# A change to a kernel

A Trainium2 kernel in raw Bass for eight cores. Each change is traced through the code before it is run; then its result is given, and at the end why.

## The inputs

From the reference program:

~~~python
kernel_name = 'mk_macaron_d1_jaxref_1024_d0da2c'
~~~

The reference program's inputs, by name, type and shape, before any split over the cores:

~~~text
L0_attn_hidden_states: float32 [8, 4096, 1024]
L0_attn_w_q: float32 [1024, 1024]
L0_attn_w_k: float32 [1024, 1024]
L0_attn_w_v: float32 [1024, 1024]
L0_attn_w_o: float32 [1024, 1024]
L0_attn_gate: float32 [1]
L0_attn_memory: float32 [1024, 1024]
L0_attn_memory_norm: float32 [1024]
L0_ffn_cn_w1: float32 [1024, 1024]
L0_ffn_cn_b1: float32 [1024]
L0_ffn_cn_w2: float32 [1024, 512]
L0_ffn_cn_b2: float32 [512]
L0_ffn_cn_w3: float32 [512, 256]
L0_ffn_cn_b3: float32 [256]
L0_ffn_cn_w4: float32 [256, 1]
L0_ffn_cn_b4: float32 [1]
L0_ffn_gc_w1: float32 [1024, 512]
L0_ffn_gc_b1: float32 [512]
L0_ffn_gc_w2: float32 [512, 256]
L0_ffn_gc_b2: float32 [256]
L0_ffn_gc_w3: float32 [256, 1]
L0_ffn_gc_b3: float32 [1]
L0_ffn_adaptive_range: float32 [1]
~~~

## The kernel

This version passes the check below. Parts that the changes do not touch are left out, as marked.

~~~python
import numpy as np
from contextlib import ExitStack
import concourse.bass as bass
import concourse.mybir as mybir
from concourse.bass_utils import run_bass_kernel_spmd
F32 = mybir.dt.float32
BF16 = mybir.dt.bfloat16
AF = mybir.ActivationFunctionType
ALU = mybir.AluOpType
AX = mybir.AxisListType
D = 1024
SEQ = 4096
DT = 8
T = 512
NB = SEQ // T
NTT = 4
LN_EPS = 1e-5
EPS = 1e-6
P_B1, P_B2, P_B3, P_GB1, P_GB2, P_MN, P_W4, P_GW3 = 0, 8, 12, 14, 18, 20, 28, 30
# ... lines 20 to 25 left out
FILL_FIRST = [(0, 0, 0), (2, 2, 5), (2, 3, 0)]
FOLD_ONLY = [(1, 1, 3), (1, 1, 3), (3, 3, 0)]
FOLD_MORE = [(3, 2, 0), (3, 2, 0), (3, 3, 0)]
VALUES = [(1, 1, 1), (1, 1, 1), (1, 1, 0)]
# ... lines 30 to 35 stand in the diff
P_SUMS = {4 * b + 7: b for b in range(2, NB - 1)}
P_LAST = 10
QK_ORDER = ["qk"] + ["kq"] * (NB - 1)
def qk_index(which, b, et):
# ... lines 40 to 42 left out
def part(table, k, place, first=0):
    first += sum(sum(f) for f in table[:k]) + sum(table[k][:place])
# ... lines 45 to 65 left out
    def up(self, key, by=1):
        self.n += by
        self.counts[key] = self.n
        return self.sem, by
    def at(self, key):
        if self.final:
            return self.sem, self.counts[key]
        return self.sem, self.counts.get(key, 1)
    def now(self):
        return self.sem, self.n
class Banks:
# ... lines 77 to 80 left out
    def take(self, key):
        self.slots[key] = (self.n % 8, self.n // 8)
        self.n += 1
        return self.slots[key]
    def at(self, key):
        if self.final:
            return self.slots[key]
        return self.slots.get(key, (0, 0))
# ... lines 89 to 92 left out
def emit(plan, final):
# ... lines 94 to 96 left out
    def din(name, shape):
        return nc.dram_tensor(name, shape, F32, kind="ExternalInput").ap()
# ... lines 99 to 115 left out
    x1_d = nc.dram_tensor("x1_d", [SEQ, D], F32, kind="Internal").ap()
    x2_d = nc.dram_tensor("x2_d", [SEQ, D], F32, kind="Internal").ap()
    top = [1152]
    def sb(name, shape, dt, off=None):
        n = int(np.prod(shape[1:])) * (4 if dt == F32 else 2)
        if off is None:
            off = top[0]
            top[0] += -(-n // 32) * 32
        return nc.alloc_sbuf_tensor_at(name, shape, dt, offset=off), off
    w1, _ = sb("w1", [128, DT, D], BF16)
    w2, _ = sb("w2", [128, DT, 512], BF16)
    w3, _ = sb("w3", [128, 4, 256], BF16)
    w4r, _ = sb("w4r", [128, 2, 128], BF16)
    gw3r, _ = sb("gw3r", [128, 2, 128], BF16)
    wq_sb, xa = sb("wq_sb", [128, DT, D], BF16)
    wk_sb, _ = sb("wk_sb", [128, DT, D], BF16)
    wvo, _ = sb("wvo", [128, DT, D], BF16)
    wmo, xa3 = sb("wmo", [128, DT, D], BF16)
    x0_ring, _ = sb("x0_ring", [128, 8, D], F32, xa + 16384)
    wv_st, _ = sb("wv_st", [128, DT, D], BF16, xa)
    wo_st, _ = sb("wo_st", [128, DT, D], BF16, xa + 16384)
    mem_st, _ = sb("mem_st", [128, DT, D], BF16, xa)
    gw1a, _ = sb("gw1a", [128, DT, 512], BF16, xa)
    gw2a, _ = sb("gw2a", [128, 4, 256], BF16, xa + 8192)
    u_x, _ = sb("u_x", [128, DT, T], BF16, xa3)
    v_x, _ = sb("v_x", [128, DT, T], BF16, xa3 + 8192)
    gw1c, _ = sb("gw1c", [128, DT, 512], BF16, xa + 16384)
    gw2c, _ = sb("gw2c", [128, 4, 256], BF16, xa + 16384 + 8192)
    s_f, sf = sb("s_f", [128, DT, D], F32)
    s_bf, sbf = sb("s_bf", [128, DT, D], BF16)
    u_a, _ = sb("u_a", [128, 2, DT, T], BF16, sf)
    v_a, _ = sb("v_a", [128, 2, DT, T], BF16, sf + 16384)
    u_c, _ = sb("u_c", [128, 2, DT, T], BF16, sf)
    v_c, _ = sb("v_c", [128, 2, DT, T], BF16, sf + 16384)
    p1_a, _ = sb("p1_a", [128, DT, T], BF16, sbf)
    h1_a, _ = sb("h1_a", [128, DT, T], BF16, sbf + 8192)
    p1_c, _ = sb("p1_c", [128, DT, T], BF16, sbf)
    h1_c, _ = sb("h1_c", [128, DT, T], BF16, sbf + 8192)
    xt, _ = sb("xt", [128, 2, DT, T], BF16)
    xr, xro = sb("xr", [128, 4, D], F32)
    xtok, _ = sb("xtok", [128, NTT, D], BF16)
    xtok_b, _ = sb("xtok_b", [128, NTT, D], BF16, xro)
    r0 = top[0]
    top[0] += 40960
    ffn = {}
    for ph in "AC":
        ffn[ph] = dict(
            w1n=sb("w1n_" + ph, [128, 4, D], BF16, r0 if ph == "A" else xa)[0],
            h2=sb("h2_" + ph, [128, 4, T], BF16, r0 + 16384)[0],
            h3=sb("h3_" + ph, [128, 2, T], BF16, r0 + 20480)[0],
            ctr=sb("ctr_" + ph, [128, 12, 32], F32, r0 + 22528)[0],
            kt=sb("kt_" + ph, [128, 2, T], F32, r0 + 32768 if ph == "A" else xa + 8192)[0],
            xs=sb("xs_" + ph, [128, 4, T], BF16, r0 + 36864 if ph == "A" else xa + 12288)[0],
            cbf=sb("cbf_" + ph, [128, T], BF16, r0 + 30720)[0],
            th=sb("th_" + ph, [128, 3, T], F32, r0 + 24576)[0])
    tq_a, _ = sb("tq_a", [128, 2, D], F32, r0 + 8192)
    tq_7, _ = sb("tq_7", [128, NTT, D], F32, sf)
# ... lines 173 to 178 stand in the diff
    sq, _ = sb("sq", [128, DT, T], BF16, r0 + 24576)
    a_t, _ = sb("a_t", [128, 1280], BF16, r0 + 32768)
    ebuf, _ = sb("ebuf", [128, 2, T], BF16, r0 + 36864)
    zmn, _ = sb("zmn", [128, DT, 2], BF16, r0 + 38912)
    A_OFF = [0, 512, 896, 1152]
    idb, _ = sb("idb", [128, 128], BF16)
    mask, _ = sb("mask", [128, T], BF16)
    onesz, _ = sb("onesz", [128, 128], BF16)
    pack, _ = sb("pack", [128, P_N], F32)
    ones32, _ = sb("ones32", [128, 128], F32, r0 + 24576)
    iota_a, _ = sb("iota_a", [128, 128], F32, r0 + 28672)
    iota_b, _ = sb("iota_b", [128, 128], F32, r0 + 29696)
    half, _ = sb("half", [128, 2], F32)
    misc, _ = sb("misc", [128, 16], F32)
    b4h, gb3h, kap, ar7 = (misc[:, i:i + 1] for i in range(4))
    tg, omg, gact, mnp = (misc[:, i:i + 1] for i in range(4, 8))
    c0 = {"A": misc[:, 8:9], "C": misc[:, 9:10]}
    gtan = {"A": misc[:, 10:11], "C": misc[:, 11:12]}
    gsig, actv = misc[:, 12:13], misc[:, 13:14]
    bnq, _ = sb("bnq", [128, 2, NTT, 4, 6], F32)
    mv, _ = sb("mv", [128, 2, NTT, 2], F32)
    st_r, _ = sb("st_r", [128, 32], F32)
    st_nm, _ = sb("st_nm", [128, 32], F32)
    st_nmr, _ = sb("st_nmr", [128, 32], F32)
    st_hr, _ = sb("st_hr", [128, 32], F32)
    st_ir, _ = sb("st_ir", [128, 32], F32, r0 + 24064)
    st_q, _ = sb("st_q", [128, 32], F32, r0 + 24192)
    st_mup, _ = sb("st_mup", [128, 32], F32, r0 + 24320)
    tmp, _ = sb("tmp", [128, 12, 4], F32)
    qsum, _ = sb("qsum", [128, NTT, 4], F32)
    ck, _ = sb("ck", [128, 3, NTT], F32, r0 + 24448)
    tk, _ = sb("tk", [128, 2, 8, NTT], F32)
    rlm, _ = sb("rlm", [128, 2, 2, NTT], F32, r0 + 35840)
    macc, _ = sb("macc", [128, DT, NB], F32)
    msum, _ = sb("msum", [128, DT], F32, r0 + 31744)
    m_bf, _ = sb("m_bf", [128, DT], BF16, r0 + 31776)
    h1g, _ = sb("h1g", [128, 4], BF16, r0 + 31808)
    h2g, _ = sb("h2g", [128, 2], BF16, r0 + 31840)
    zacc, _ = sb("zacc", [128, DT], F32, r0 + 35904)
    zf, _ = sb("zf", [128, DT], F32, r0 + 35936)
    assert top[0] <= 229344, top[0]
    ps = nc.alloc_psum_tensor("ps", [128, 8, 512], F32)
    def sem(name):
        return st.enter_context(nc.semaphore(name))
    def sig(name):
        return Signal(sem(name), plan.setdefault(name, {}), final)
    bank_full = [sem(f"bank_full{i}") for i in range(8)]
    bank_free = [sem(f"bank_free{i}") for i in range(8)]
    banks = Banks(plan.setdefault("banks", {}), final)
    const_ld = sig("const_ld")
    x0_ld = [sig(f"x0_ld{i}") for i in range(8)]
    xr_ld = [sig(f"xr_ld{i}") for i in range(4)]
    xr_st = [sig(f"xr_st{i}") for i in range(4)]
    xt_ld = [sig(f"xt_ld{i}") for i in range(2)]
    xn1_st = [sig(f"xn1_st{i}") for i in range(8)]
    xn2_st = [sig(f"xn2_st{i}") for i in range(4)]
    xn3_st = [sig(f"xn3_st{i}") for i in range(4)]
    sk_st = sig("sk_st")
# ... lines 237 to 254 left out
    mul_ok = sig("mul_ok")
    pre_ok = sig("pre_ok")
    turn_ok = sig("turn_ok")
    h1_ok = sig("h1_ok")
    ctr_ok = sig("ctr_ok")
    tok_ok = sig("tok_ok")
    norm_ok = sig("norm_ok")
    x_ok = sig("x_ok")
    xs_ok = sig("xs_ok")
    tq_ok = sig("tq_ok")
    zinit_ok = sig("zinit_ok")
    msum_ok = sig("msum_ok")
    c0_ok = sig("c0_ok")
    e_ok = sig("e_ok")
# ... lines 269 to 274 stand in the diff
        return tq_7[:, tt, :] if b == NB - 1 else tq_a[:, tt % 2, :]
    def uv_buffers(ph, b):
        return ffn[ph]["u"][SLOT[ph][b]], ffn[ph]["v"][SLOT[ph][b]]
    def xtok_tile(ph, b, tt):
        return (xtok_b if ph == "P" and b % 2 == 1 else xtok)[:, tt, :]
    def xt_item(ph, b):
# ... lines 281 to 286 stand in the diff
        bk, use = banks.at(key)
        return bank_full[bk], use + 1
    def freed_at(key):
        bk, use = banks.at(key)
        return bank_free[bk], use + 1
    def tensor_program(te):
        def take(key):
            bk, use = banks.take(key)
            if use:
                te.wait_ge(bank_free[bk], use)
            return bk
        def transposes(ph, b):
            for bk2 in range(4):
# ... lines 300 to 309 left out
                i.then_inc(bank_full[bk], 1)
# ... lines 311 to 334 left out
        def layer2(ph, b, k):
            bks = [take(("L2", ph, b, k, et)) for et in range(4)]
# ... lines 337 to 347 left out
        def layer3(ph, b, k):
            bks = [take(("L3", ph, b, k, et)) for et in range(2)]
# ... lines 350 to 387 left out
        def fold_group(which, g):
            src = wv_st if which == "v" else mem_st
# ... lines 390 to 455 left out
        def memory_out(b, tt, eh):
# ... lines 457 to 466 left out
            i.then_inc(bank_full[bk], 1)
        def local_out(b, tt, eh):
# ... lines 469 to 482 left out
            i.then_inc(bank_full[bk], 1)
        def state_group(b, g):
# ... lines 485 to 492 left out
            i.then_inc(bank_full[bk], 1)
        def filler(ph, b, k, place):
            for kind, which, g in fillers(ph, b, k, place):
                if kind == "UV":
                    uv_group(ph, which, g)
                elif kind == "F":
# ... lines 499 to 501 left out
        def cycle(ph, b, k):
            layer2(ph, b, k)
            filler(ph, b, k, 0)
            layer3(ph, b, k)
# ... lines 506 to 511 stand in the diff
                  start=True, stop=True).then_inc(bank_full[bk], 1)
        transposes("P", 0)
        token_sums("P", 0)
# ... lines 515 to 563 left out
                    state_group(b, g)
        for g in range(NG):
            uv_group("C", 0, g)
            if g == 11:
# ... lines 568 to 576 stand in the diff
            if ph == "A" and b > 0:
                s.wait_ge(*xn2_st[tt].at(b - 1))
            elif ph == "A":
                s.wait_ge(*xn1_st[tt].at(4 * (NB - 2) + tt))
                s.wait_ge(*full_at(("M", "P", NB - 2)))
            elif ph == "B":
                s.wait_ge(*(xn3_st[tt].at(b - 1) if b > 0 else xn2_st[tt].at(NB - 1)))
                if b > 0 and tt == 0:
                    s.wait_ge(*full_at(("M", "B", b - 1)))
            elif b >= 2:
                s.wait_ge(*full_at(("M", "P", b - 2)))
                if b >= 4:
                    s.wait_ge(*xn1_st[i % 8].at(i - 8))
            if ph == "P":
                s.wait_ge(*x0_ld[i % 8].at(i))
                s.wait_ge(*stat_ok.at(i // 2))
                src, scale, bias = x0_ring[:, i % 8, :], st_r[:, i:i + 1], st_nmr[:, i:i + 1]
            elif ph == "A":
                s.wait_ge(*norm_ok.at(b))
                s.wait_ge(*x_ok.at((ph, i)))
                src, scale, bias = (xr[:, tt, :], tk[:, b % 2, 5, tt:tt + 1],
                                    tk[:, b % 2, 6, tt:tt + 1])
            else:
                s.wait_ge(*nrm_ok.at((b, tt)))
                src, scale, bias = xr[:, tt, :], st_r[:, i:i + 1], st_nmr[:, i:i + 1]
            s.activation(out=xtok_tile(ph, b, tt), in_=src, func=AF.Identity, scale=scale,
                         bias=bias).then_inc(*xn_ok.up((ph, b, tt)))
        def transposed(b):
            for bk2 in range(2):
                bk, use = banks.at(("T", "P", b, bk2))
                s.wait_ge(bank_full[bk], use + 1)
                s.activation(out=pair(xt[:, b], bk2),
                             in_=ps[:, bk, :].bitcast(BF16).rearrange("p (a t) -> p a t", a=2),
                             func=AF.Copy).then_inc(bank_free[bk], 1)
# ... lines 611 to 622 left out
        def spread(ph, b, tt):
            x, t, sc = xr[:, tt, :], spread_buffer(ph, b, tt), tk[:, b % 2]
            s.wait_ge(*tok_ok.at((ph, b)))
            s.wait_ge(*xr_ld[tt].at(xr_item(ph, 4 * b + tt)))
            if ph == "A" and b < NB - 1:
                if 4 * b + tt >= 2:
                    s.wait_ge(*x_ok.at((ph, 4 * b + tt - 2)))
            elif ph == "C" and b > 0:
                s.wait_ge(*x_ok.at((ph, 4 * b + tt - 4)))
            for q, src, m, a in ((0, 2, 1, 3), (1, 3, 2, 4), (2, 0, 2, 4), (3, 1, 1, 3)):
                i = s.activation(out=t[:, q * 256:(q + 1) * 256],
                                 in_=x[:, src * 256:(src + 1) * 256], func=AF.Identity,
                                 scale=sc[:, m, tt:tt + 1], bias=sc[:, a, tt:tt + 1])
            i.then_inc(*tq_ok.up((ph, b, tt)))
        def gelu1(ph, b, k, p):
            if k == 0:
                s.wait_ge(*freed_at(("UV", ph, b, 3 * (2 * p + 1) + 1)))
                src = pair(uv_buffers(ph, b)[0], p)
            else:
                s.wait_ge(*pre_ok.at((ph, b, k, p)))
                src = pair(ffn[ph]["p1"], p)
# ... lines 644 to 647 left out
        def gelu2(ph, b, k):
            for et in range(4):
                bk, use = banks.at(("L2", ph, b, k, et))
                s.wait_ge(bank_full[bk], use + 1)
                s.activation(out=ffn[ph]["h2"][:, et, :], in_=ps[:, bk, :], func=AF.Gelu,
                             bias=pack[:, P_B2 + et:P_B2 + et + 1]).then_inc(bank_free[bk], 1)
        def gelu3(ph, b, k):
            for et in range(2):
                bk, use = banks.at(("L3", ph, b, k, et))
                s.wait_ge(bank_full[bk], use + 1)
                s.activation(out=ffn[ph]["h3"][:, et, :], in_=ps[:, bk, :], func=AF.Gelu,
                             bias=pack[:, P_B3 + et:P_B3 + et + 1]).then_inc(bank_free[bk], 1)
        def tanh4(ph, b, k):
# ... lines 661 to 664 left out
            s.activation(out=ffn[ph]["th"][:, k, :], in_=ps[:, bk, :], func=AF.Tanh, scale=0.5,
                         bias=b4h).then_inc(bank_free[bk], 1)
        def gnet(ph, layer):
            bk, use = banks.at(("G", ph, layer))
            s.wait_ge(bank_full[bk], use + 1)
            if layer == 1:
                for et in range(4):
                    i = s.activation(out=h1g[:, et:et + 1], in_=ps[:, bk, et:et + 1], func=AF.Gelu,
                                     bias=pack[:, P_GB1 + et:P_GB1 + et + 1])
            elif layer == 2:
                for et in range(2):
                    i = s.activation(out=h2g[:, et:et + 1], in_=ps[:, bk, et:et + 1], func=AF.Gelu,
                                     bias=pack[:, P_GB2 + et:P_GB2 + et + 1])
            else:
                i = s.activation(out=gtan[ph], in_=ps[:, bk, 0:1], func=AF.Tanh, scale=0.5,
                                 bias=gb3h)
            i.then_inc(bank_free[bk], 1)
        def fold_group(which, g):
# ... lines 683 to 685 left out
            s.wait_ge(bank_full[bk], use + 1)
            dst = wvo if which == "v" else wmo
            s.activation(out=dst[:, g // 2, 0:T], in_=ps[:, bk, :],
                         func=AF.Copy).then_inc(bank_free[bk], 1)
        def value_group(b, g):
            bk, use = banks.at(("VO", b, g))
            s.wait_ge(bank_full[bk], use + 1)
            s.activation(out=v_sb[:, g // 2, (g % 2) * T:(g % 2 + 1) * T], in_=ps[:, bk, :],
                         func=AF.Copy).then_inc(bank_free[bk], 1)
# ... lines 695 to 702 left out
        def cycle(ph, b, k):
# ... lines 704 to 725 left out
            if b > 0 and k < 2:
                spread(ph, b - 1, 2 * k)
            if b > 0 and k == 2:
# ... lines 729 to 734 stand in the diff
            if n >= 2:
                s.wait_ge(*freed_at(qk_key(n - 2)))
            s.wait_ge(bank_full[bk], use + 1)
            s.activation(out=ebuf[:, n % 2, :], in_=ps[:, bk, :],
                         func=AF.Exp).then_inc(*e_ok.up(n))
        def state_group(b, g):
            dt, eh = g // 2, g % 2
            s.wait_ge(*freed_at(("S", b, g)))
            if b > 0 and g == 0:
                s.wait_ge(*full_at(("PL", b, NTT - 1, 1)))
# ... lines 745 to 747 left out
        s.wait_ge(*const_ld.at("pack"))
        s.activation(out=tg, in_=pack[:, P_GATE:P_GATE + 1], func=AF.Tanh,
                     scale=0.5).then_inc(*gate_ok.up("gate"))
        for tt in range(NTT):
# ... lines 752 to 769 left out
        for tt in range(1, NTT):
# ... lines 771 to 782 left out
        for b in range(NB):
# ... lines 784 to 801 left out
            for tt in range(3):
                normalize("B", b, tt)
        k_group("C", 0, 0)
        k_group("C", 0, 3)
        normalize("B", NB - 1, 3)
        nc.scalar.preload_act_table_set("gelu_and_others")
        for g in range(6, NG):
            k_group("C", 0, g)
            if g in (13, 16, 19):
# ... lines 811 to 821 stand in the diff
            v.wait_ge(*dve_seq.now())
        def statistics(ph, b, tt):
            if tt == 0 and b >= 2:
                v.wait_ge(*stat2_ok.at((ph, b - 2)))
            elif tt == 0 and ph == "B":
                v.wait_ge(*stat2_ok.at(("P", NB - 2 + b)))
            if ph == "P":
                v.wait_ge(*x0_ld[(4 * b + tt) % 8].at(4 * b + tt))
                src = x0_ring[:, (4 * b + tt) % 8, :]
            else:
                v.wait_ge(*freed_at(("PL", b, tt, 1)))
                src = xr[:, tt, :]
# ... lines 834 to 838 left out
        def transposed(b):
            for bk2 in range(2, 4):
                bk, use = banks.at(("T", "P", b, bk2))
                v.wait_ge(bank_full[bk], use + 1)
                v.tensor_copy(out=pair(xt[:, b], bk2),
                              in_=ps[:, bk, :].bitcast(BF16).rearrange("p (a t) -> p a t", a=2)
                              ).then_inc(bank_free[bk], 1)
        def uv_group(ph, b, g):
# ... lines 847 to 849 left out
            u, vv = uv_buffers(ph, b)
            bk, use = banks.at(("UV", ph, b, g))
            v.wait_ge(*freed_at(("UV", ph, b, 3 * et)))
            v.wait_ge(bank_full[bk], use + 1)
            if which == 1:
                v.scalar_tensor_tensor(out=u[:, et, :], in0=ps[:, bk, :],
                                       scalar=pack[:, P_B1 + et:P_B1 + et + 1],
                                       in1=ffn[ph]["kt"][:, et % 2, :], op0=ALU.add,
                                       op1=ALU.add).then_inc(bank_free[bk], 1)
            else:
                v.tensor_tensor(out=vv[:, et, :], in0=ffn[ph]["kt"][:, et % 2, :],
                                in1=ps[:, bk, :], op=ALU.subtract).then_inc(bank_free[bk], 1)
# ... lines 862 to 907 left out
        def token_couplings(ph, b):
            v.wait_ge(*freed_at(("L4", ph, b, 2)))
            if b > 0:
                v.wait_ge(*tok_ok.at((ph, b - 1)))
            rows = ffn[ph]["th"][:, :, :].rearrange("p k t -> p (k t)")
            for q in range(4):
                i = v.transpose(out=ffn[ph]["ctr"][32 * q:32 * q + 32, :, :],
                                in_=rows[32 * q:32 * q + 32, :].rearrange(
                                    "p (a t) -> p a t", t=128)[:, :, 32 * q:32 * q + 32])
            i.then_inc(*ctr_ok.up((ph, b)))
        def coupled(ph, b, k):
            u, vv = uv_buffers(ph, b)
            p1 = ffn[ph]["p1"]
            c = ffn[ph]["cbf"][:, :].unsqueeze(1).broadcast_to([128, 2, T])
            v.wait_ge(*freed_at(("L4", ph, b, k - 1)))
            step(v.tensor_scalar(out=ffn[ph]["cbf"][:, :], in0=ffn[ph]["th"][:, k - 1, :],
                                 scalar1=kap, scalar2=c0[ph], op0=ALU.mult, op1=ALU.add))
            term = p1 if k == 1 else u
            if k == 1:
                v.wait_ge(*freed_at(("UV", ph, b, NG - 1)))
            for p in range(5):
                if p < 4:
                    i = v.tensor_tensor(out=pair(term, p), in0=pair(vv, p), in1=c, op=ALU.mult)
                    i.then_inc(*mul_ok.up((ph, b, k, p)))
                if p > 0:
                    v.wait_ge(*mul_ok.at((ph, b, k, p - 1)))
                    i = v.tensor_tensor(out=pair(p1, p - 1), in0=pair(p1, p - 1),
                                        in1=pair(u, p - 1), op=ALU.add)
                    i.then_inc(*pre_ok.up((ph, b, k, p - 1)))
# ... lines 937 to 940 left out
        def turn(ph, b):
            u, vv = uv_buffers(ph, b)
            c = ffn[ph]["cbf"][:, :].unsqueeze(1).broadcast_to([128, 2, T])
            for p in range(5):
                if p < 4:
                    i = v.tensor_tensor(out=pair(u, p), in0=pair(u, p), in1=c, op=ALU.mult)
                    i.then_inc(*turn_ok.up((ph, b, p)))
                if p > 0:
                    v.wait_ge(*turn_ok.at((ph, b, p - 1)))
                    i = v.tensor_tensor(out=pair(vv, p - 1), in0=pair(vv, p - 1),
                                        in1=pair(u, p - 1), op=ALU.subtract)
# ... lines 952 to 958 stand in the diff
        def fold_group(which, g):
            if g % 2 == 0:
                return
            bk, use = banks.at(("F", which, g))
            v.wait_ge(bank_full[bk], use + 1)
            dst = wvo if which == "v" else wmo
            v.tensor_copy(out=dst[:, g // 2, T:D], in_=ps[:, bk, :]).then_inc(bank_free[bk], 1)
# ... lines 966 to 971 left out
        def cycle(ph, b, k):
# ... lines 973 to 976 left out
            if k > 0:
                coupled(ph, b, k)
                filler(ph, b, k - 1, 2)
                if b > 0:
                    combine(ph, b - 1, k - 1)
                if k == 1:
                    turn(ph, b)
                elif b > 0:
                    combine(ph, b - 1, 2)
            filler(ph, b, k, 0)
# ... lines 987 to 992 stand in the diff
            v.wait_ge(*e_ok.at(n))
            step(v.tensor_scalar(out=ebuf[:, n % 2, :], in0=ebuf[:, n % 2, :], scalar1=1.0,
                                 scalar2=None, op0=ALU.min))
            if which == "q":
                v.scalar_tensor_tensor(out=sq[:, et, :], in0=ps[:, bk, :], scalar=1.0,
                                       in1=ebuf[:, n % 2, :], op0=ALU.add,
                                       op1=ALU.max).then_inc(bank_free[bk], 1)
            else:
                if et == 0:
                    v.wait_ge(*(sk_st.at(b - 1) if b else norm_ok.at(NB - 1)))
                v.scalar_tensor_tensor(out=sk[:, et, :], in0=ps[:, bk, :], scalar=1.0,
                                       in1=ebuf[:, n % 2, :], op0=ALU.add, op1=ALU.max,
                                       accum_out=zacc[:, et:et + 1]).then_inc(bank_free[bk], 1)
        def state(b):
            for g in range(16):
# ... lines 1008 to 1010 left out
                v.wait_ge(bank_full[bk], use + 1)
# ... lines 1012 to 1016 left out
                i.then_inc(bank_free[bk], 1)
        def attention(b):
            if b == 0:
                step(v.memset(zmn[:, :, :], 0.0))
                v.tensor_copy(out=zmn[:, :, 1],
                              in_=pack[:, P_MN:P_MN + DT]).then_inc(*zmn_ok.up(0))
# ... lines 1023 to 1098 left out
        bk, use = banks.at(("ACTIVE",))
        v.wait_ge(bank_full[bk], use + 1)
        v.tensor_scalar(out=actv, in0=ps[:, bk, 0:1], scalar1=EPS, scalar2=None,
                        op0=ALU.is_ge).then_inc(bank_free[bk], 1)
        v.wait_ge(bank_free[bk], use + 1)
        v.tensor_tensor(out=gact, in0=gsig, in1=actv, op=ALU.mult).then_inc(*misc_ok.up("misc"))
        v.wait_ge(*misc_ok.at("misc"))
        for tt in range(NTT):
# ... lines 1107 to 1135 left out
        token_couplings("A", NB - 1)
        combine("A", NB - 2, 3)
        for b in range(NB):
            attention(b)
        for g in range(NG):
            uv_group("C", 0, g)
            if g == 11:
                token_sums("B", NB - 1)
# ... lines 1144 to 1156 stand in the diff
            g.wait_ge(*pool_seq.now())
        def tt_(o, a, b, op):
            step(g.tensor_tensor(out=o, in0=a, in1=b, op=op))
        def ts_(o, a, s1, s2, op0, op1=None):
            if op1 is None:
                step(g.tensor_scalar(out=o, in0=a, scalar1=s1, scalar2=None, op0=op0))
            else:
                step(g.tensor_scalar(out=o, in0=a, scalar1=s1, scalar2=s2, op0=op0, op1=op1))
# ... lines 1165 to 1192 left out
        def tile_statistics(b, tt):
            n = 4 * b + tt
            mean, var = mv[:, b % 2, tt, 0:1], mv[:, b % 2, tt, 1:2]
            g.wait_ge(*bn_ok.at(("B", b, tt)))
# ... lines 1197 to 1205 left out
        def couplings(ph, b):
# ... lines 1207 to 1209 left out
            g.wait_ge(*ctr_ok.at((ph, b)))
            g.wait_ge(*c0_ok.at(ph))
            if b > 1:
                g.wait_ge(*x_ok.at((ph, 4 * (b - 2) + 3)))
# ... lines 1214 to 1217 left out
            c1, c2, c3 = (ck[:, i, :] for i in range(3))
# ... lines 1219 to 1232 left out
            g.tensor_tensor(out=o[4], in0=t[7], in1=t[8],
                            op=ALU.subtract).then_inc(*tok_ok.up((ph, b)))
            if ph == "A":
                g.wait_ge(*tok_ok.at((ph, b)))
# ... lines 1237 to 1240 left out
                tt_(t[4], t[1], t[1], ALU.mult)
                tt_(t[2], t[2], t[4], ALU.add)
                tt_(t[2], t[2], st_q[:, c], ALU.mult)
                tt_(t[4], t[1], st_mup[:, c], ALU.mult)
                tt_(t[6], t[4], t[4], ALU.mult)
                tt_(t[2], t[2], t[6], ALU.subtract)
                ts_(t[2], t[2], LN_EPS, None, ALU.add)
                tt_(o[5], t[2], half[:, 0:1].broadcast_to([128, 4]), ALU.pow)
# ... lines 1249 to 1254 stand in the diff
            g.wait_ge(*(freed_at(("PL", b, tt, 1)) if ph == "B" else x_ok.at((ph, i))))
            g.dma_start(out=dst[i * 128:(i + 1) * 128, :],
                        in_=xr[:, tt, :]).then_inc(*xr_st[tt].up(xr_item(ph, i), 16))
# ... lines 1258 to 1262 left out
        def load(dst, src, n, step, signal, key):
            for t in range(0, n, step):
                g.dma_start(out=dst[:, t:t + step, :],
                            in_=src[:, t:t + step, :]).then_inc(*signal.up(key, 16))
# ... lines 1267 to 1310 left out
        for tt in range(NTT):
            store_tile("A", NB - 1, tt)
        for tt in range(NTT):
            store_normalized("A", NB - 1, tt)
        for b in range(NB):
# ... lines 1316 to 1319 left out
            for tt in range(NTT):
                tile_statistics(b, tt)
                store_tile("B", b, tt)
# ... lines 1323 to 1334 stand in the diff
        def load_tiles(ph, b):
            src = {"A": hs, "B": x1_d, "C": x2_d}[ph]
            for tt in range(NTT):
                i = 4 * b + tt
                n = xr_item(ph, i)
                if n < 4:
# ... lines 1341 to 1352 stand in the diff
            n = xt_item(ph, b) - 2
            if n < NB:
                q.wait_ge(*freed_at(("UV", "A", n, NG - 1)))
            elif n < 2 * NB:
# ... lines 1357 to 1359 left out
            for tt in range(NTT):
                if ph == "A":
                    q.wait_ge(*xn1_st[(4 * b + tt) % 8].at(4 * b + tt))
                else:
                    q.wait_ge(*(xn2_st if ph == "B" else xn3_st)[tt].at(b))
            q.dma_start(out=xt[:, b % 2], in_=src[b],
                        transpose=True).then_inc(*xt_ld[b % 2].up((ph, b), 16))
        def transpose_sk(b):
# ... lines 1368 to 1371 left out
            if b > 0:
                q.wait_ge(*full_at(("S", b - 1, 15)))
            else:
                q.wait_ge(*x_ok.at(("A", 4 * NB - 5)))
            q.dma_start(out=skt[:, :, :], in_=sk_d[b],
                        transpose=True).then_inc(*skt_ld.up(b, 16))
        q.dma_start(out=pack[:, :], in_=packed).then_inc(*const_ld.up("pack", 16))
# ... lines 1379 to 1403 left out
        for b in range(NB):
            if b == 0:
                transpose_sk(b)
            load_tiles("B", b)
            if 0 < b < NB - 1:
                transpose_sk(b)
            if b + 2 < NB:
                load_xt("B", b + 2)
            else:
                load_xt("C", b + 2 - NB)
        load_tiles("C", 0)
        load_xt("C", 2)
        for b in range(1, NB):
            if b + 2 < NB:
                load_xt("C", b + 2)
            load_tiles("C", b)
    with nc.Block() as blk:
        blk.tensor(tensor_program)
        blk.scalar(scalar_program)
        blk.vector(vector_program)
        blk.gpsimd(gpsimd_program)
        blk.sync(sync_program)
# ... lines 1426 to 1467 left out
~~~

## The check

Each version is built for the chip and then run in the instruction-level simulator with its race detector on. The run must end, and the outputs must be finite and agree with the reference within bounds. A version can fail by a data race, a semaphore race, a deadlock, NaN or inf, wrong values, a read of memory that it has not written, or a refusal by the build. The simulator fills memory that was never written with NaN and refuses most reads of bytes that still belong to an earlier tile.

## Change 1, to the kernel above

~~~diff
--- before.py
+++ after.py
@@ -30,6 +30,8 @@
 AHEAD = {"A": [2, 3, 4, None, 5, 6, 7, None], "C": [1, 2, 3, 4, 5, 6, 7, None]}
 SLOT = {"A": [0, 1, 2, 0, 1, 0, 1, 0], "C": [0, 1, 0, 1, 0, 1, 0, 1]}
 FOLD_V, FOLD_M = 3, 5
+LAST = NB - 1
+HT = T // 2
 P_UV = {**{4 + i: (0, i) for i in range(8)}, **{12 + i: (1, i) for i in range(5)},
         18: (1, 5), 19: (1, 6), 20: (1, 7), 24: (2, 0), 25: (2, 1)}
 P_L2, P_L3, P_L4 = 17, 19, 20
@@ -173,6 +175,9 @@
     tq_c, _ = sb("tq_c", [128, NTT, D], F32, xa + 32768)
     ffn["A"].update(u=[u_a[:, 0], u_a[:, 1], u_x], v=[v_a[:, 0], v_a[:, 1], v_x], p1=p1_a, h1=h1_a)
     ffn["C"].update(u=[u_c[:, 0], u_c[:, 1]], v=[v_c[:, 0], v_c[:, 1]], p1=p1_c, h1=h1_c)
+    xr_7, _ = sb("xr_7", [128, NTT, D], F32, xa3)
+    tq_7c, _ = sb("tq_7c", [128, NTT, D], F32, r0)
+    lin, _ = sb("lin", [128, 2, 5, NTT], F32, r0 + 24064)
     v_sb, _ = sb("v_sb", [128, NTT, D], BF16, r0)
     skt, _ = sb("skt", [128, NTT, D], BF16, r0 + 8192)
     sk, _ = sb("sk", [128, DT, T], BF16, r0 + 16384)
@@ -269,6 +274,10 @@
     rlm_ok = sig("rlm_ok")
     zmn_ok = sig("zmn_ok")
     sbf_ok = sig("sbf_ok")
+    lin_ok = sig("lin_ok")
+    tkl_ok = sig("tkl_ok")
+    tql_ok = sig("tql_ok")
+    tqp_ok = sig("tqp_ok")
     def spread_buffer(ph, b, tt):
         if ph == "C":
             return tq_c[:, tt, :]
@@ -281,6 +290,8 @@
         return "ABC".index(ph) * NB + b
     def xr_item(ph, tile):
         return "ABC".index(ph) * 32 + tile
+    def half_of(x, h):
+        return x[..., h * HT:(h + 1) * HT]
     def pair(x, p):
         return x[:, 2 * p:2 * p + 2, :]
     def full_at(key):
@@ -506,6 +517,52 @@
             filler(ph, b, k, 1)
             layer4(ph, b, k)
             filler(ph, b, k, 2)
+        def last_layer2(k, h, bks, kts):
+            for kt in kts:
+                if kt % 2 == 0:
+                    te.wait_ge(*h1_ok.at(("C", LAST, 0, kt // 2) if k == 0 else
+                                         ("C", LAST, k, kt // 2, h)))
+                for et in range(4):
+                    if kt == 0:
+                        bks.append(take(("L2", "C", LAST, k, et, h)))
+                    i = te.matmul(out=ps[:, bks[et], 0:HT], lhsT=w2[:, kt, et * 128:(et + 1) * 128],
+                                  rhs=half_of(ffn["C"]["h1"][:, kt, :], h), start=(kt == 0),
+                                  stop=(kt == DT - 1))
+                    if kt == DT - 1:
+                        i.then_inc(bank_full[bks[et]], 1)
+        def last_layer3(k, h):
+            bks = [take(("L3", "C", LAST, k, et, h)) for et in range(2)]
+            for kt in range(4):
+                te.wait_ge(*freed_at(("L2", "C", LAST, k, kt, h)))
+                for et in range(2):
+                    i = te.matmul(out=ps[:, bks[et], 0:HT], lhsT=w3[:, kt, et * 128:(et + 1) * 128],
+                                  rhs=half_of(ffn["C"]["h2"][:, kt, :], h), start=(kt == 0),
+                                  stop=(kt == 3))
+                    if kt == 3:
+                        i.then_inc(bank_full[bks[et]], 1)
+        def last_layer4(k, h):
+            bk = take(("L4", "C", LAST, k, h))
+            for kt in range(2):
+                te.wait_ge(*freed_at(("L3", "C", LAST, k, kt, h)))
+                i = te.matmul(out=ps[:, bk, 0:HT], lhsT=w4r[:, kt, :],
+                              rhs=half_of(ffn["C"]["h3"][:, kt, :], h),
+                              start=(kt == 0), stop=(kt == 1))
+            i.then_inc(bank_full[bk], 1)
+        def last_cycles():
+            behind = None
+            for k in range(3):
+                for h in range(2):
+                    bks = []
+                    last_layer2(k, h, bks, range(0, 3))
+                    if behind is not None:
+                        last_layer3(*behind)
+                    last_layer2(k, h, bks, range(3, 6))
+                    if behind is not None:
+                        last_layer4(*behind)
+                    last_layer2(k, h, bks, range(6, 8))
+                    behind = k, h
+            last_layer3(*behind)
+            last_layer4(*behind)
         bk = take(("ACTIVE",))
         te.wait_ge(*misc_ok.at("mn"))
         te.matmul(out=ps[:, bk, 0:1], lhsT=ones32[:, :], rhs=mnp,
@@ -568,9 +625,10 @@
                 token_sums("B", NB - 1)
             if g in (13, 16, 19):
                 gnet("C", (13, 16, 19).index(g) + 1)
-        for b in range(NB):
+        for b in range(LAST):
             for k in range(3):
                 cycle("C", b, k)
+        last_cycles()
     def scalar_program(s):
         def normalize(ph, b, tt):
             i = 4 * b + tt
@@ -729,6 +787,60 @@
                 spread(ph, b - 1, 3)
                 if ph == "A":
                     normalize("A", b - 1, 2)
+        def last_gelu1(k, h, p):
+            s.wait_ge(*pre_ok.at(("C", LAST, k, p, h)))
+            s.activation(out=half_of(pair(ffn["C"]["h1"], p), h),
+                         in_=half_of(pair(ffn["C"]["p1"], p), h),
+                         func=AF.Gelu).then_inc(*h1_ok.up(("C", LAST, k, p, h)))
+        def last_gelu2(k, h, et):
+            bk, use = banks.at(("L2", "C", LAST, k, et, h))
+            s.wait_ge(bank_full[bk], use + 1)
+            s.activation(out=half_of(ffn["C"]["h2"][:, et, :], h), in_=ps[:, bk, 0:HT], func=AF.Gelu,
+                         bias=pack[:, P_B2 + et:P_B2 + et + 1]).then_inc(bank_free[bk], 1)
+        def last_gelu3(k, h):
+            for et in range(2):
+                bk, use = banks.at(("L3", "C", LAST, k, et, h))
+                s.wait_ge(bank_full[bk], use + 1)
+                s.activation(out=half_of(ffn["C"]["h3"][:, et, :], h), in_=ps[:, bk, 0:HT],
+                             func=AF.Gelu,
+                             bias=pack[:, P_B3 + et:P_B3 + et + 1]).then_inc(bank_free[bk], 1)
+        def last_tanh(k, h):
+            if k == 0 and h == 0:
+                s.wait_ge(*ctr_ok.at(("C", LAST - 1)))
+            bk, use = banks.at(("L4", "C", LAST, k, h))
+            s.wait_ge(bank_full[bk], use + 1)
+            s.activation(out=half_of(ffn["C"]["th"][:, k, :], h), in_=ps[:, bk, 0:HT], func=AF.Tanh,
+                         scale=0.5, bias=b4h).then_inc(bank_free[bk], 1)
+        def last_cycles():
+            for k in range(3):
+                for h in range(2):
+                    nxt = (k, 1) if h == 0 else (k + 1, 0)
+                    first = nxt[0] == 0 or nxt[0] == 3
+                    last_gelu2(k, h, 0)
+                    last_gelu2(k, h, 1)
+                    if not first:
+                        last_gelu1(*nxt, 0)
+                    last_gelu2(k, h, 2)
+                    if not first:
+                        last_gelu1(*nxt, 1)
+                    last_gelu2(k, h, 3)
+                    if not first:
+                        last_gelu1(*nxt, 2)
+                        last_gelu1(*nxt, 3)
+                    last_gelu3(k, h)
+                    last_tanh(k, h)
+                    if (k, h) == (0, 1):
+                        spread("C", LAST - 1, 0)
+                    elif (k, h) == (1, 1):
+                        spread("C", LAST - 1, 1)
+            s.wait_ge(*tkl_ok.at(1))
+            s.wait_ge(*xr_ld[2].at(xr_item("C", 4 * LAST + 2)))
+            sc = tk[:, LAST % 2]
+            for q, src, m, a in ((0, 2, 1, 3), (1, 3, 2, 4), (2, 0, 2, 4), (3, 1, 1, 3)):
+                i = s.activation(out=tq_7c[:, 2, q * 256:(q + 1) * 256],
+                                 in_=xr_7[:, 2, src * 256:(src + 1) * 256], func=AF.Identity,
+                                 scale=sc[:, m, 2:3], bias=sc[:, a, 2:3])
+            i.then_inc(*tql_ok.up(2))
         def elu(b, which, et):
             n = qk_index(which, b, et)
             bk, use = banks.at(("QK", which, b, et))
@@ -811,11 +923,10 @@
                 gnet("C", (13, 16, 19).index(g) + 1)
         for p in range(4):
             gelu1("C", 0, 0, p)
-        for b in range(NB):
+        for b in range(LAST):
             for k in range(3):
                 cycle("C", b, k)
-        for tt in range(NTT):
-            spread("C", NB - 1, tt)
+        last_cycles()
     def vector_program(v):
         def step(i):
             i.then_inc(*dve_seq.up(dve_seq.n))
@@ -952,7 +1063,10 @@
             step(i)
         def combine(ph, b, tt):
             x = xr[:, tt, :]
-            v.wait_ge(*tq_ok.at((ph, b, tt)))
+            if (ph, b) == ("C", LAST - 1) and tt > 1:
+                v.wait_ge(*tqp_ok.at(tt))
+            else:
+                v.wait_ge(*tq_ok.at((ph, b, tt)))
             v.scalar_tensor_tensor(out=x, in0=x, scalar=tk[:, b % 2, 0, tt:tt + 1],
                                    in1=spread_buffer(ph, b, tt), op0=ALU.mult,
                                    op1=ALU.add).then_inc(*x_ok.up((ph, 4 * b + tt)))
@@ -987,6 +1101,102 @@
             filler(ph, b, k, 1)
             if k == 2 and b + 1 < NB and AHEAD[ph][b + 1] is not None:
                 feature_sums(ph, AHEAD[ph][b + 1])
+        def last_coupled(k, h):
+            u, vv = uv_buffers("C", LAST)
+            p1 = ffn["C"]["p1"]
+            c = half_of(ffn["C"]["cbf"], h)
+            cb = c.unsqueeze(1).broadcast_to([128, 2, HT])
+            v.wait_ge(*freed_at(("L4", "C", LAST, k - 1, h)))
+            step(v.tensor_scalar(out=c, in0=half_of(ffn["C"]["th"][:, k - 1, :], h),
+                                 scalar1=kap, scalar2=c0["C"], op0=ALU.mult, op1=ALU.add))
+            term = p1 if k == 1 else u
+            for p in range(5):
+                if p < 4:
+                    i = v.tensor_tensor(out=half_of(pair(term, p), h), in0=half_of(pair(vv, p), h),
+                                        in1=cb, op=ALU.mult)
+                    i.then_inc(*mul_ok.up(("C", LAST, k, p, h)))
+                if p > 0:
+                    v.wait_ge(*mul_ok.at(("C", LAST, k, p - 1, h)))
+                    i = v.tensor_tensor(out=half_of(pair(p1, p - 1), h),
+                                        in0=half_of(pair(p1, p - 1), h),
+                                        in1=half_of(pair(u, p - 1), h), op=ALU.add)
+                    i.then_inc(*pre_ok.up(("C", LAST, k, p - 1, h)))
+        def last_turn(h):
+            u, vv = uv_buffers("C", LAST)
+            c = half_of(ffn["C"]["cbf"], h).unsqueeze(1).broadcast_to([128, 2, HT])
+            for p in range(5):
+                if p < 4:
+                    i = v.tensor_tensor(out=half_of(pair(u, p), h), in0=half_of(pair(u, p), h), in1=c,
+                                        op=ALU.mult)
+                    i.then_inc(*turn_ok.up(("C", LAST, p, h)))
+                if p > 0:
+                    v.wait_ge(*turn_ok.at(("C", LAST, p - 1, h)))
+                    i = v.tensor_tensor(out=half_of(pair(vv, p - 1), h),
+                                        in0=half_of(pair(vv, p - 1), h),
+                                        in1=half_of(pair(u, p - 1), h), op=ALU.subtract)
+            step(i)
+        def last_columns(k, h):
+            v.wait_ge(*freed_at(("L4", "C", LAST, k, h)))
+            if k == 0 and h == 0:
+                v.wait_ge(*tok_ok.at(("C", LAST - 1)))
+            row = half_of(ffn["C"]["th"][:, k, :], h)
+            n = 4 * k + 2 * h
+            for q in range(4):
+                i = v.transpose(out=ffn["C"]["ctr"][32 * q:32 * q + 32, n:n + 2, :],
+                                in_=row[32 * q:32 * q + 32, :].rearrange(
+                                    "p (a t) -> p a t", t=128)[:, :, 32 * q:32 * q + 32])
+            i.then_inc(*ctr_ok.up(("C", LAST, k, h)))
+        def last_scalars(h):
+            n = 8 + 2 * h
+            o = tk[:, LAST % 2, 0:5, 2 * h:2 * h + 2]
+            th = ffn["C"]["ctr"][:, n:n + 2, 0].unsqueeze(1).broadcast_to([128, 5, 2])
+            v.wait_ge(*ctr_ok.at(("C", LAST, 2, h)))
+            v.wait_ge(*lin_ok.at(h))
+            v.wait_ge(*x_ok.at(("C", 4 * LAST - 5)))
+            step(v.tensor_tensor(out=o, in0=lin[:, 1, :, 2 * h:2 * h + 2], in1=th, op=ALU.mult))
+            v.tensor_tensor(out=o, in0=o, in1=lin[:, 0, :, 2 * h:2 * h + 2],
+                            op=ALU.add).then_inc(*tkl_ok.up(h))
+        def last_spread(tt):
+            v.wait_ge(*tkl_ok.at(tt // 2))
+            v.wait_ge(*xr_ld[tt].at(xr_item("C", 4 * LAST + tt)))
+            sc = tk[:, LAST % 2]
+            for q, src, m, a in ((0, 2, 1, 3), (1, 3, 2, 4), (2, 0, 2, 4), (3, 1, 1, 3)):
+                i = v.tensor_scalar(out=tq_7c[:, tt, q * 256:(q + 1) * 256],
+                                    in0=xr_7[:, tt, src * 256:(src + 1) * 256],
+                                    scalar1=sc[:, m, tt:tt + 1], scalar2=sc[:, a, tt:tt + 1],
+                                    op0=ALU.mult, op1=ALU.add)
+            i.then_inc(*tql_ok.up(tt))
+        def last_combine(tt):
+            x = xr_7[:, tt, :]
+            v.wait_ge(*tql_ok.at(tt))
+            v.scalar_tensor_tensor(out=x, in0=x, scalar=tk[:, LAST % 2, 0, tt:tt + 1],
+                                   in1=tq_7c[:, tt, :], op0=ALU.mult,
+                                   op1=ALU.add).then_inc(*x_ok.up(("C", 4 * LAST + tt)))
+        def last_cycles():
+            token_couplings("C", LAST - 1)
+            combine("C", LAST - 2, 3)
+            for h in range(2):
+                last_coupled(1, h)
+                last_turn(h)
+                last_columns(0, h)
+            last_coupled(2, 0)
+            last_columns(1, 0)
+            combine("C", LAST - 1, 0)
+            last_coupled(2, 1)
+            last_columns(1, 1)
+            combine("C", LAST - 1, 2)
+            combine("C", LAST - 1, 3)
+            last_columns(2, 0)
+            last_scalars(0)
+            combine("C", LAST - 1, 1)
+            for tt in range(2):
+                last_spread(tt)
+                last_combine(tt)
+            last_columns(2, 1)
+            last_scalars(1)
+            last_spread(3)
+            last_combine(3)
+            last_combine(2)
         def elu(b, which, et):
             n = qk_index(which, b, et)
             bk, use = banks.at(("QK", which, b, et))
@@ -1144,13 +1354,10 @@
                 mean_of_tokens("C")
         feature_sums("C", 1)
         coupling_offset("C")
-        for b in range(NB):
+        for b in range(LAST):
             for k in range(3):
                 cycle("C", b, k)
-        token_couplings("C", NB - 1)
-        combine("C", NB - 2, 3)
-        for tt in range(NTT):
-            combine("C", NB - 1, tt)
+        last_cycles()
     def gpsimd_program(g):
         def step(i):
             i.then_inc(*pool_seq.up(pool_seq.n))
@@ -1249,6 +1456,53 @@
                 tt_(t[4], st_nm[:, c], t[4], ALU.subtract)
                 g.tensor_tensor(out=o[6], in0=t[4], in1=o[5],
                                 op=ALU.mult).then_inc(*norm_ok.up(b))
+        def pool_spread(b, tt):
+            x, t, sc = xr[:, tt, :], spread_buffer("C", b, tt), tk[:, b % 2]
+            g.wait_ge(*tok_ok.at(("C", b)))
+            g.wait_ge(*xr_ld[tt].at(xr_item("C", 4 * b + tt)))
+            g.wait_ge(*x_ok.at(("C", 4 * b + tt - 4)))
+            for q, src, m, a in ((0, 2, 1, 3), (1, 3, 2, 4), (2, 0, 2, 4), (3, 1, 1, 3)):
+                i = g.tensor_scalar(out=t[:, q * 256:(q + 1) * 256],
+                                    in0=x[:, src * 256:(src + 1) * 256],
+                                    scalar1=sc[:, m, tt:tt + 1], scalar2=sc[:, a, tt:tt + 1],
+                                    op0=ALU.mult, op1=ALU.add)
+            i.then_inc(*tqp_ok.up(tt))
+        def last_couplings(h):
+            c, hr, nm = slice(2 * h, 2 * h + 2), st_hr, st_nm
+            n = slice(4 * LAST + 2 * h, 4 * LAST + 2 * h + 2)
+            base, slope = [lin[:, 0, i, c] for i in range(5)], [lin[:, 1, i, c] for i in range(5)]
+            t = [tmp[:, i, 0:2] for i in range(8)]
+            g.wait_ge(*ctr_ok.at(("C", LAST, 1, h)))
+            for k in range(2):
+                ts_(ck[:, k, c], ffn["C"]["ctr"][:, 4 * k + 2 * h:4 * k + 2 * h + 2, 0], kap, c0["C"],
+                    ALU.mult, ALU.add)
+            c1, c2 = ck[:, 0, c], ck[:, 1, c]
+            tt_(t[0], c1, c2, ALU.mult)
+            ts_(t[0], t[0], -1.0, 1.0, ALU.mult, ALU.add)
+            tt_(t[1], c1, c2, ALU.add)
+            tt_(slope[1], t[0], hr[:, n], ALU.mult)
+            tt_(base[1], t[1], hr[:, n], ALU.mult)
+            ts_(base[0], slope[1], 1.0, None, ALU.add)
+            ts_(slope[0], base[1], -1.0, None, ALU.mult)
+            ts_(base[2], base[1], -1.0, None, ALU.mult)
+            ts_(slope[2], slope[1], -1.0, None, ALU.mult)
+            tt_(t[2], slope[1], base[1], ALU.add)
+            tt_(t[3], slope[1], base[1], ALU.subtract)
+            tt_(base[3], t[2], nm[:, n], ALU.mult)
+            tt_(base[4], t[3], nm[:, n], ALU.mult)
+            tt_(slope[3], t[3], nm[:, n], ALU.mult)
+            ts_(slope[4], base[3], -1.0, None, ALU.mult)
+            for i in range(5):
+                ts_(t[4], slope[i], c0["C"], None, ALU.mult)
+                tt_(base[i], base[i], t[4], ALU.add)
+            i = g.tensor_scalar(out=lin[:, 1, :, c], in0=lin[:, 1, :, c], scalar1=kap, scalar2=None,
+                                op0=ALU.mult)
+            i.then_inc(*lin_ok.up(h))
+        def store_last(tt):
+            i = 4 * LAST + tt
+            g.wait_ge(*x_ok.at(("C", i)))
+            g.dma_start(out=out[i * 128:(i + 1) * 128, :],
+                        in_=xr_7[:, tt, :]).then_inc(*xr_st[tt].up(xr_item("C", i), 16))
         def store_tile(ph, b, tt):
             dst = {"A": x1_d, "B": x2_d, "C": out}[ph]
             i = 4 * b + tt
@@ -1323,12 +1577,22 @@
                 if tt > 0:
                     store_normalized("B", b, tt - 1)
             store_normalized("B", b, NTT - 1)
-        for b in range(NB):
+        for b in range(LAST):
             couplings("C", b)
             if b > 0:
                 store_tile("C", b - 1, 3)
-            for tt in range(3 if b < NB - 1 else NTT):
-                store_tile("C", b, tt)
+            if b < LAST - 1:
+                for tt in range(3):
+                    store_tile("C", b, tt)
+        pool_spread(LAST - 1, 2)
+        pool_spread(LAST - 1, 3)
+        last_couplings(0)
+        store_tile("C", LAST - 1, 0)
+        last_couplings(1)
+        for tt in (2, 3, 1):
+            store_tile("C", LAST - 1, tt)
+        for tt in (0, 1, 3, 2):
+            store_last(tt)
         for tt in range(NTT):
             g.wait_ge(*xr_st[tt].at(xr_item("C", 4 * (NB - 1) + tt)))
     def sync_program(q):
@@ -1341,12 +1605,14 @@
                     q.wait_ge(*full_at(("M", "P", NB - 1)))
                     for k in range(4, 8):
                         q.wait_ge(*xn1_st[k].at(4 * (NB - 2) + k))
-                if n >= 4:
+                if (ph, b) == ("C", LAST):
+                    q.wait_ge(*full_at(("PL", NB - 1, NTT - 1, 1)))
+                elif n >= 4:
                     q.wait_ge(*xr_st[tt].at(n - 4))
                     before = "ABC"[(n - 4) // 32], ((n - 4) % 32) // 4
                     if before[0] != "C":
                         q.wait_ge(*xn_ok.at((before[0], before[1], tt)))
-                q.dma_start(out=xr[:, tt, :],
+                q.dma_start(out=(xr_7 if (ph, b) == ("C", LAST) else xr)[:, tt, :],
                             in_=src[i * 128:(i + 1) * 128, :]).then_inc(*xr_ld[tt].up(n, 16))
         def load_xt(ph, b):
             src = {"A": xn1_d, "B": xn2_d, "C": xn3_d}[ph]
~~~

### Trace

1. The hunks in diff order.
   - Constants: `LAST`=7, `HT`=256.
   - Buffers: `xr_7` (16384 B at xa3), `tq_7c` (16384 B at r0), `lin` (160 B at r0+24064).
   - Signals: `lin_ok`, `tkl_ok`, `tql_ok`, `tqp_ok`, plus the helper `half_of`.
   - Tensor: `last_layer2/3/4` and `last_cycles` work on token halves, with new bank keys ending in h.
   - Scalar: half-width gelus and tanh, spreads of block 6 tiles 0 and 1, and one spread of block 7 tile 2 that signals `tql_ok.up(2)`.
   - Vector: `combine` waits `tqp_ok` for block 6 tiles 2 and 3. `last_coupled`, `last_turn`, `last_columns`, `last_scalars`, `last_spread` and `last_combine` are new.
   - Pool: `pool_spread`, `last_couplings`, `store_last`, and a new store order.
   - Sync: the C block 7 load goes to `xr_7` and waits on the last PL group instead of `xr_st`.

2. Space. The new names carry explicit offsets, so `top[0]` does not grow. `xr_7` covers exactly `wmo` (8·1024·2 = 16384 B). `u_x` and `v_x` lie there too, but `SLOT["C"]` uses only 0 and 1. `tq_7c` ends at r0+16384, where `h2` starts. `ctr` ends at r0+22528+1536 = r0+24064, where `lin` starts, and `lin` ends at r0+24224, below `ck` and `th`. It covers `st_ir` and part of `st_q`. Of those, the printed read of `st_q` is in the `ph == "A"` branch of `couplings`. No collision is seen.

3. Tensor order and banks. Does L2(1,0) need something queued behind it? Its first wait is `h1_ok` for (7,1,0,h=0), which needs `pre_ok`, which needs `freed_at(("L4","C",7,0,0))`. `last_layer4(0,0)` is issued inside the (0,1) trip, before it. On scalar, `last_gelu1(1,0,·)` comes during trip (0,1), after `last_tanh(0,0)`. L3(0,1) follows kt 0 to 2 of (1,0), whose h1 pairs 0 and 1 scalar produces before `last_gelu3(0,1)`. Each half takes 4+2+1 = 7 banks and releases them in the same order. This part closes.

4. `last_coupled(1,h)` drops the wait on UV group NG-1. Is `vv` of the last et complete? The first two L2 half-groups take 8 banks, so the UV bank used last is retaken under a `bank_free` wait before L4(0,0) is reached. The wait on the freed L4(0,0) therefore covers it.

5. Reuse of `th`, `ctr` and `tk`. `last_tanh(0,0)` waits `ctr_ok` of block 6, `last_columns(0,0)` waits `tok_ok` of block 6, and `last_scalars` waits `x_ok` of tile 4·7−5 = 23, the last combine of block 5, which used `tk[:,1]`. These close.

6. `tkl_ok` and `lin_ok` each have one incrementing engine, vector and Pool, in key order 0 then 1. `tqp_ok` is incremented only by Pool, 2 then 3, and vector waits in that order. They close.

7. `tql_ok` needs its own count. `Signal.up` does `self.n += by` and `self.counts[key] = self.n`, with one `n` and one semaphore for all keys. Scalar's `last_cycles` has `i.then_inc(*tql_ok.up(2))`. Vector's `last_spread` has `i.then_inc(*tql_ok.up(tt))` for tt 0, 1, 3. So two engines increment one semaphore. Which gets the lower counts? The block calls `blk.scalar(scalar_program)` before `blk.vector(vector_program)`, so the scalar text is traced first:
   - key 2 → 1
   - key 0 → 2
   - key 1 → 3
   - key 3 → 4

8. Do the real increments reach those values in time? Vector runs `last_columns(2,0)`, `last_scalars(0)` (`tkl_ok` becomes 1), `combine("C",6,1)`, then `last_spread(0)`, which raises `tql_ok` from 0 to 1. `last_combine(0)` then runs `v.wait_ge(*tql_ok.at(0))`, a wait for 2. The missing increment can come only from scalar, since vector's other ones stand behind this wait.

9. Scalar's increment follows `s.wait_ge(*tkl_ok.at(1))`, a wait for 2. That second `tkl_ok` increment is in `last_scalars(1)`, which vector issues after both trips of `for tt in range(2)`, and so after `last_combine(0)`. Vector waits for scalar, and scalar waits for vector. Could another increment of `tql_ok` exist? The signal is new in this diff, and only these two lines raise it. The cycle holds on every schedule.

10. If the programs were traced in the other order, the counts would be 0→1, 1→2, 3→3, 2→4 and the cycle would vanish. The printed order of the `blk.` calls settles it the other way.

11. Sync loads. With the `xr_st` wait gone, load(C,7,tt) is issued right behind load(C,6,3) and can be in flight beside load(C,6,tt), both adding 16 to `xr_ld[tt]`. `pool_spread(6,3)` waits for the block 6 count. The Trainium skill's DMA page warns that when two in-flight DMAs share one semaphore, a wait can pass on the later one's early engine increments. This is a possible early pass of a wait that depends on timing. Whether the detector objects to two loads from one queue is not shown.

12. `xr_st[tt]` also has two stores possibly in flight, but the only remaining wait after them is for the final total. The PL wait for `xr_7` stands after the last B output group. The reads of `x2_d` follow the earlier C block 0 waits on the same queue. Pool's `tensor_scalar` touches only SBUF. Nothing more is found there.

13. Weighing. The `xr_ld` overlap is a real weakness and could be reported as a semaphore race, but it depends on completion timing and on how the detector treats one queue. The `tql_ok` cycle is certain: vector waits for 2 with the semaphore at 1, and scalar's contribution waits on vector. Block 7 should never finish, so the run is expected to stop in a deadlock.

Verdict before the run: it deadlocks (chance of passing: 3 in 100).

### Result

The version failed with a semaphore race.

~~~text
SemaphoreRace: SP (I-19692) increments semaphore 127:xr_ld2 from 368 to 384 and is not ordered after Pool (I-19003)'s wait for it >= 368, which can be met by SP (I-19684) (incremented it to 368) and also by this update: on hardware the wait may pass after either.
~~~

## Trying a fix

Step 11 found it: `xr_ld2` reaches 368 with block 6's load and 384 with block 7's; the latter is ordered after neither Pool's wait nor that load. The sync queue must wait for block 6's load, for every `tt`. Steps 7 to 9's `tql_ok` cycle needs a separate count.

~~~diff
--- before.py
+++ after.py
@@ -841,5 +841,5 @@
                                  in_=xr_7[:, 2, src * 256:(src + 1) * 256], func=AF.Identity,
                                  scale=sc[:, m, 2:3], bias=sc[:, a, 2:3])
-            i.then_inc(*tql_ok.up(2))
+            i.then_inc(*tq_ok.up(("C", LAST, 2)))
         def elu(b, which, et):
             n = qk_index(which, b, et)
@@ -1169,5 +1169,5 @@
         def last_combine(tt):
             x = xr_7[:, tt, :]
-            v.wait_ge(*tql_ok.at(tt))
+            v.wait_ge(*(tq_ok.at(("C", LAST, tt)) if tt == 2 else tql_ok.at(tt)))
             v.scalar_tensor_tensor(out=x, in0=x, scalar=tk[:, LAST % 2, 0, tt:tt + 1],
                                    in1=tq_7c[:, tt, :], op0=ALU.mult,
@@ -1608,4 +1608,5 @@
                 if (ph, b) == ("C", LAST):
                     q.wait_ge(*full_at(("PL", NB - 1, NTT - 1, 1)))
+                    q.wait_ge(*xr_ld[tt].at(n - 4))
                 elif n >= 4:
                     q.wait_ge(*xr_st[tt].at(n - 4))
~~~

Block 7's increment now comes after the increment that each block 6 wait counts, and block 6's loads need nothing from block 7's `xr_7` loads. Scalar's tile 2 spread raises `tq_ok`, which the printed code raises only on scalar, so `tql_ok` counts 1, 2, 3 on vector alone. No buffer or semaphore is added. The remaining risk is an ordering fault in the new half-block code that the first error hid; none is seen in the printed lines. Chance of passing: 83 in 100.

The patched version passed the check.

The run confirms the two mends together, not on a chip; neither was run alone, so the `tq_ok` hunk is unproven by itself. The patch cures the race: SP waits for block 6's load of a tile before issuing block 7's load of it. That gives up the overlap of those two loads. Semaphores of their own for the `xr_7` loads, with their readers' waits moved there, would be another place to mend.

## Why change 1 failed

The message gives the rule: an update that can also meet a wait must be ordered. After the wait, or after the increments that it counted, is enough. Before the change, `q.wait_ge(*xr_st[tt].at(n - 4))` protected block 7's load, since block 6's store follows the combine and the spread that had waited. The PL wait is a phase B event. On a chip Pool could read part of `xr` stale.

The trace in hindsight. Step 11 found the cause but called it "a possible early pass of a wait that depends on timing", and step 13 ranked it below the cycle. The missing order is a property of the program, and the message objects to the order alone. Step 11 named `pool_spread(6,3)`; the message names `xr_ld2`, so tile 2.

Steps 7 to 9 hold as arithmetic, but no run showed that deadlock. It lies later, because vector must first pass `combine("C", LAST - 1, 2)`, whose `tqp_ok` comes after Pool's wait for block 6's load. SP's increment needs neither vector's `last_combine(0)` nor scalar's tile 2 spread of block 7, nor anything behind them. Placing the two faults along that chain would have shown that the race is met first. The patched version does not have the cycle, since scalar now raises `tq_ok`.

To carry over. When a change drops the wait that separated two DMA loads on one semaphore, check whether the later load's increment is still ordered after every wait for the earlier count, or after the increments that the wait counts, and place that fault before a deadlock whose path runs through that wait, provided that the later increment does not itself stand behind the deadlock.
